# Attention and output-projection schedule rework: K projections split across heads, new homes for late w_o and first FFN weights, LN3 normalisation and transposes rescheduled

A Trainium2 kernel in raw Bass for eight cores, reviewed for correctness before it was run.

## The reference

~~~python
import numpy as np
import jax
import jax.numpy as jnp
def _softmax(x, axis=-1):
    return jax.nn.softmax(x, axis=axis)
def _gelu(x):
    return jax.nn.gelu(x, approximate=True)
def _silu(x):
    return jax.nn.silu(x)
def _sigmoid(x):
    return jax.nn.sigmoid(x)
def _layernorm(x, axis=-1, eps=1e-5):
    m = jnp.mean(x, axis=axis, keepdims=True)
    v = jnp.var(x, axis=axis, keepdims=True)
    return (x - m) / jnp.sqrt(v + eps)
def _scatter_add(tgt, idx, src, axis=0):
    return tgt.at[idx].add(src)
def _segment_sum(src, seg, n):
    return jax.ops.segment_sum(src, seg, n)
kernel_name = 'mk_sandwich_d1_jaxref_2048_1ad3da'
def setup_inputs(seed: int = 0):
    np.random.seed(seed)
    _w = jnp.asarray
    def _L0_attn_setup():
        import jax, jax.numpy as jnp
        import numpy as np
        HIDDEN_DIM = 2048
        NUM_HEADS = 16
        HEAD_DIM = HIDDEN_DIM // NUM_HEADS
        key = jax.random.key(seed)
        ks = jax.random.split(key, 5)
        B, S, D = (1, 2048, HIDDEN_DIM)
        scale = 1.0 / np.sqrt(D)
        return {'x': jax.random.normal(ks[0], (B, S, D), dtype=jnp.float32), 'w_q': jax.random.normal(ks[1], (D, D), dtype=jnp.float32) * scale, 'w_k': jax.random.normal(ks[2], (D, D), dtype=jnp.float32) * scale, 'w_v': jax.random.normal(ks[3], (D, D), dtype=jnp.float32) * scale, 'w_o': jax.random.normal(ks[4], (D, D), dtype=jnp.float32) * scale}
    _L0_attn_in = _L0_attn_setup()
    def _L0_ffn_setup():
        import jax, jax.numpy as jnp
        import numpy as np
        DIM_IN = 2048
        DIM_HIDDEN = 8192
        key = jax.random.key(seed)
        k_x, k_g, k_u, k_d = jax.random.split(key, 4)
        s_in = 1.0 / np.sqrt(DIM_IN)
        s_hid = 1.0 / np.sqrt(DIM_HIDDEN)
        x = jax.random.normal(k_x, (4, 2048, DIM_IN), dtype=jnp.float32)
        w_gate = jax.random.uniform(k_g, (DIM_HIDDEN, DIM_IN), jnp.float32, -s_in, s_in)
        w_up = jax.random.uniform(k_u, (DIM_HIDDEN, DIM_IN), jnp.float32, -s_in, s_in)
        w_down = jax.random.uniform(k_d, (DIM_IN, DIM_HIDDEN), jnp.float32, -s_hid, s_hid)
        return {'x': x, 'w_gate': w_gate, 'w_up': w_up, 'w_down': w_down}
    _L0_ffn_in = _L0_ffn_setup()
    _d = {
        "L0_attn_x": _L0_attn_in["x"],
        "L0_attn_w_q": _L0_attn_in["w_q"],
        "L0_attn_w_k": _L0_attn_in["w_k"],
        "L0_attn_w_v": _L0_attn_in["w_v"],
        "L0_attn_w_o": _L0_attn_in["w_o"],
        "L0_ffn_w_gate": _L0_ffn_in["w_gate"],
        "L0_ffn_w_up": _L0_ffn_in["w_up"],
        "L0_ffn_w_down": _L0_ffn_in["w_down"],
    }
    _x0 = _d["L0_attn_x"]
    _d["L0_attn_x"] = jax.random.normal(jax.random.fold_in(jax.random.key(seed), 1), (4, 2048, 2048), dtype=_x0.dtype)
    del _x0
    return _d
def reference(L0_attn_x, L0_attn_w_q, L0_attn_w_k, L0_attn_w_v, L0_attn_w_o, L0_ffn_w_gate, L0_ffn_w_up, L0_ffn_w_down):
    def _L0_attn_ref(x, w_q, w_k, w_v, w_o):
        import jax, jax.numpy as jnp
        import numpy as np
        HIDDEN_DIM = 2048
        NUM_HEADS = 16
        HEAD_DIM = HIDDEN_DIM // NUM_HEADS
        B, S, D = x.shape
        H, Hd = (NUM_HEADS, HEAD_DIM)
        q = (x @ w_q.T).reshape(B, S, H, Hd)
        k = (x @ w_k.T).reshape(B, S, H, Hd)
        v = (x @ w_v.T).reshape(B, S, H, Hd)
        scale = 1.0 / np.sqrt(Hd).astype(np.float32)
        scores = jnp.einsum('bqhd,bkhd->bhqk', q, k) * scale
        p = jax.nn.softmax(scores, axis=-1)
        o = jnp.einsum('bhqk,bkhd->bqhd', p, v).reshape(B, S, D)
        return o @ w_o.T
    def _L0_ffn_ref(x, w_gate, w_up, w_down):
        import jax, jax.numpy as jnp
        import numpy as np
        DIM_IN = 2048
        DIM_HIDDEN = 8192
        gate = jnp.einsum('bsd,hd->bsh', x, w_gate)
        up = jnp.einsum('bsd,hd->bsh', x, w_up)
        gated = jax.nn.silu(gate) * up
        return jnp.einsum('bsh,dh->bsd', gated, w_down)
    x = L0_attn_x
    x = x + _layernorm(_L0_attn_ref(_layernorm(x, axis=-1), L0_attn_w_q, L0_attn_w_k, L0_attn_w_v, L0_attn_w_o), axis=-1)
    x = x + _layernorm(_L0_ffn_ref(_layernorm(x, axis=-1), L0_ffn_w_gate, L0_ffn_w_up, L0_ffn_w_down), axis=-1)
    return x
~~~

## The kernel before

This version passed the check below.

~~~python
import contextlib
import numpy as np
import concourse.bass as bass
import concourse.mybir as mybir
from concourse.bass_utils import run_bass_kernel_spmd
F32 = mybir.dt.float32
BF16 = mybir.dt.bfloat16
U8 = mybir.dt.uint8
AF = mybir.ActivationFunctionType
ALU = mybir.AluOpType
D = 2048
S = 2048
NQ = 1024
H = 16
NKC = 16
NTC = 16
NQC = 8
NHC = 64
EPS = 1e-5
QK = float(np.float32(1.0) / np.float32(np.sqrt(128.0)))
SH = 3.0
LN1T_O = 0
VT_O = 65536
OT_O = 131072
W_O = 163840
R_O = W_O + 12288
C_O = R_O + 34816
class Ctr:
    __slots__ = ("s", "n")
    def __init__(self, s):
        self.s = s
        self.n = 0
class Buf:
    __slots__ = ("h", "wid")
    def __init__(self, h, wid):
        self.h = h
        self.wid = wid
    def __call__(self, off, *dims):
        return bass.AP(self.h, off, [[self.wid, 128]] + [list(d) for d in dims])
    def r(self, off, n):
        return bass.AP(self.h, off, [[self.wid, 128], [1, n]])
def build_nc():
    nc = bass.Bass("TRN2", target_bir_lowering=False)
    xb = nc.dram_tensor("xb", [S, D], F32, kind="ExternalInput").ap()
    wq = nc.dram_tensor("wq", [H, 128, D], F32, kind="ExternalInput").ap()
    wk = nc.dram_tensor("wk", [H, 128, D], F32, kind="ExternalInput").ap()
    wv = nc.dram_tensor("wv", [4, 4, 128, D], F32, kind="ExternalInput").ap()
    wo = nc.dram_tensor("wo", [NKC, 128, D], F32, kind="ExternalInput").ap()
    wg = nc.dram_tensor("wg", [NHC, 128, D], F32, kind="ExternalInput").ap()
    wu = nc.dram_tensor("wu", [NHC, 128, D], F32, kind="ExternalInput").ap()
    wd = nc.dram_tensor("wd", [4, 16, 128, D], F32, kind="ExternalInput").ap()
    idn = nc.dram_tensor("idn", [128, 128], F32, kind="ExternalInput").ap()
    x2s = nc.dram_tensor("x2s", [NQ, D], F32).ap()
    out = nc.dram_tensor("out", [NQ, D], F32, kind="ExternalOutput").ap()
    es = contextlib.ExitStack()
    def at(name, off, wid, dt):
        with contextlib.ExitStack() as st:
            if off:
                st.enter_context(nc.sbuf_tensor("pad_" + name, [128, off], U8))
            h = st.enter_context(nc.sbuf_tensor(name, [128, wid], dt))
        return Buf(h, wid)
    PS = Buf(es.enter_context(nc.psum_tensor("ps", [128, 4096], F32)), 4096)
    LN1T = at("ln1t", LN1T_O, 32768, BF16)
    VT = at("vt", VT_O, 32768, BF16)
    OT = at("ot", OT_O, 16384, BF16)
    XS = at("xs", OT_O, 6144, F32)
    XN = at("xn", OT_O + 24576, 4096, BF16)
    W = at("w", W_O, 6144, BF16)
    WV = at("wvs", R_O, 16384, BF16)
    KT = at("kt", R_O, 4096, BF16)
    QT = at("qt", R_O + 8192, 2048, BF16)
    PT = at("pt", R_O + 12288, 5120, BF16)
    TA = at("ta", R_O + 22528, 1024, BF16)
    TB = at("tb", R_O + 24576, 1024, BF16)
    RB = at("rb", R_O + 26624, 1024, BF16)
    REC = at("rec", R_O + 28672, 512, F32)
    PVC = at("pvc", R_O + 30720, 1024, F32)
    TC0 = at("tc0", OT_O + 30720, 1024, BF16)
    TC1 = at("tc1", LN1T_O + 49152, 1024, BF16)
    IDENT = at("ident", C_O, 128, BF16)
    ONES = at("ones", C_O + 256, 128, BF16)
    ST = at("st", C_O + 512, 48, F32)
    MV = at("mv", C_O + 704, 8, F32)
    SDV = at("sdv", C_O + 736, 8, F32)
    FS = at("fs", C_O + 768, 192, F32)
    KON = at("kon", C_O + 1536, 2, F32)
    WO = [at("wo0", VT_O, 8192, BF16), at("wo1", VT_O + 16384, 8192, BF16),
          at("wo2", VT_O + 32768, 8192, BF16), at("wo3", LN1T_O, 8192, BF16)]
    XR = at("xr", LN1T_O + 16384, 6144, F32)
    XN3 = at("xn3", LN1T_O + 40960, 4096, BF16)
    TT = at("tt", LN1T_O + 53248, 2048, F32)
    LN3T = at("ln3t", R_O, 16384, BF16)
    WE = [at("we%d" % i, W_O + 4096 * i, 2048, BF16) for i in range(3)]
    WE += [at("we%d" % (3 + i), OT_O + 4096 * i, 2048, BF16) for i in range(3)]
    SIL = at("sil", OT_O + 12288, 2048, F32)
    RING = at("ring", OT_O, 16384, BF16)
    GA = at("ga", VT_O, 32768, BF16)
    GB = at("gb", LN1T_O, 32768, BF16)
    FO = at("fo", R_O, 12288, BF16)
    X2 = [at("x2_0", R_O + 24576, 2048, F32), at("x2_1", W_O, 2048, F32)]
    X2 += [at("x2_%d" % (2 + i), VT_O + 8192 * i, 2048, F32) for i in range(6)]
    def G(hc, off, n):
        return GA.r(1024 * hc + off, n) if hc < 32 else GB.r(1024 * (hc - 32) + off, n)
    def C(name):
        return Ctr(es.enter_context(nc.semaphore(name)))
    ops = {"t": [], "v": [], "s": [], "g": [], "y": []}
    past = {}
    def op(e, f, ctr=None, k=1):
        if ctr is None:
            ops[e].append(f)
            return None
        ctr.n += k
        ops[e].append(lambda eng, f=f, s=ctr.s, k=k: f(eng).then_inc(s, k))
        return ctr, ctr.n
    def wt(e, *toks):
        for tok in toks:
            if tok is None:
                continue
            c, v = tok
            if past.get((e, c), 0) >= v:
                continue
            past[(e, c)] = v
            ops[e].append(lambda eng, s=c.s, v=v: eng.wait_ge(s, v))
    def dma(e, dst, src, ctr):
        return op(e, lambda eng: eng.dma_start(dst, src), ctr, 16)
    def mm(dst, lhsT, rhs, start, stop, ctr=None):
        return op("t", lambda e: e.matmul(dst, lhsT, rhs, start=start, stop=stop), ctr)
    def act(dst, src, fn, ctr, bias=0.0, scale=1.0):
        return op("s", lambda e: e.activation(dst, src, fn, bias=bias, scale=scale), ctr)
    def copy_s(dst, src, ctr):
        return op("s", lambda e: e.activation(dst, src, AF.Copy), ctr)
    def tadd(dst, a, b, ctr):
        def f(e):
            with nc.allow_low_precision("bf16 softmax denominator tree"):
                return e.tensor_tensor(dst, a, b, ALU.add)
        return op("v", f, ctr)
    dI = C("dI")
    vK = C("vK")
    k_ident = dma("g", IDENT.r(0, 128), idn[:, :], dI)
    op("v", lambda e: e.memset(ONES.r(0, 128), 1.0))
    op("v", lambda e: e.memset(KON.r(0, 1), EPS))
    k_const = op("v", lambda e: e.memset(KON.r(1, 1), -SH), vK)
    wt("s", k_const)
    EPSC = KON.r(0, 1)
    NEGSH = KON.r(1, 1)
    dX = [C("dX%d" % i) for i in range(3)]
    dWV = [[C("dWV%d%d" % (i, c)) for c in range(4)] for i in range(2)]
    dW = [C("dW%d" % i) for i in range(3)]
    vB = C("vB")
    vM = C("vM")
    sSD = C("sSD")
    vRS = C("vRS")
    vXN = C("vXN")
    tT = C("tT")
    sT = C("sT")
    tV = C("tV")
    sV = C("sV")
    tG = C("tG")
    x_in, aggr, xnorm, xt_pe, lnt = {}, {}, {}, {}, {}
    bank_free = {b: None for b in range(8)}
    def x_load(tc):
        if tc >= 3:
            wt("y", xnorm[tc - 3])
        x_in[tc] = dma("y", XS.r((tc % 3) * 2048, 2048), xb[tc * 128:(tc + 1) * 128, :], dX[tc % 3])
    def row_aggr(p):
        wt("v", (vB, vB.n))
        return op("v", lambda e: e.bn_aggr(MV.r(p * 2, 2), ST.r(p * 24, 24)), vM)
    def row_rstd(p, tok):
        wt("s", tok)
        sd = act(SDV.r(p * 2, 1), MV.r(p * 2 + 1, 1), AF.Sqrt, sSD, bias=EPSC)
        wt("v", sd)
        rs = op("v", lambda e: e.reciprocal(SDV.r(p * 2 + 1, 1), SDV.r(p * 2, 1)), vRS)
        wt("v", rs)
        return rs
    def x_stats(tc):
        p, sl = tc % 2, tc % 3
        wt("v", x_in[tc], aggr.get(tc - 2))
        for c in range(4):
            op("v", lambda e, c=c: e.bn_stats(ST.r(p * 24 + c * 6, 6), XS.r(sl * 2048 + c * 512, 512)), vB)
        aggr[tc] = row_aggr(p)
    def x_norm(tc):
        p, sl = tc % 2, tc % 3
        row_rstd(p, aggr[tc])
        if tc >= 2:
            wt("v", xt_pe[tc - 2])
        xnorm[tc] = op("v", lambda e: e.tensor_scalar(
            XN.r(p * 2048, 2048), XS.r(sl * 2048, 2048), MV.r(p * 2, 1), SDV.r(p * 2 + 1, 1),
            ALU.subtract, ALU.mult), vXN)
    def x_transpose(tc):
        if tc == 0:
            wt("t", k_ident)
        wt("t", xnorm[tc])
        for q in range(4):
            wt("t", bank_free[q])
            for i in range(4):
                kc = 4 * q + i
                tok = mm(PS.r(q * 512 + i * 128, 128), XN.r((tc % 2) * 2048 + kc * 128, 128),
                         IDENT.r(0, 128), True, True, tT if i == 3 else None)
            wt("s", tok)
            bank_free[q] = copy_s(LN1T(4 * q * 2048 + tc * 128, (2048, 4), (1, 128)),
                                  PS(q * 512, (128, 4), (1, 128)), sT)
        xt_pe[tc] = tok
        lnt[tc] = bank_free[3]
    wv_in = {}
    def wv_load(g):
        for c in range(4):
            if g >= 2:
                wt("g", v_pe[(NTC - 1, g - 2)])
            wv_in[(g, c)] = dma("g", WV.r((g % 2) * 8192 + c * 2048, 2048), wv[g, c, :, :], dWV[g % 2][c])
    v_pe = {}
    v_sb = {}
    v_n = [0]
    def v_proj(tc, g):
        b = 4 + v_n[0] % 4
        v_n[0] += 1
        wt("t", lnt[tc], bank_free[b])
        for kc in range(NKC):
            if kc % 4 == 0:
                wt("t", wv_in[(g, kc // 4)])
            tok = mm(PS.r(b * 512, 512), LN1T.r(kc * 2048 + tc * 128, 128),
                     WV.r((g % 2) * 8192 + kc * 512, 512), kc == 0, kc == NKC - 1,
                     tV if kc == NKC - 1 else None)
        v_pe[(tc, g)] = tok
        wt("s", tok)
        bank_free[b] = v_sb[g] = copy_s(VT.r(g * 8192 + tc * 512, 512), PS.r(b * 512, 512), sV)
    w_in = {}
    w_done = {}
    def w_load(m):
        wt("g", w_done.get(m - 3))
        src = wq if m % 2 == 0 else wk
        w_in[m] = dma("g", W.r((m % 3) * 2048, 2048), src[m // 2, :, :], dW[m % 3])
    for tc in range(3):
        x_load(tc)
    wv_load(0)
    wv_load(1)
    for m in range(3):
        w_load(m)
    x_stats(0)
    x_stats(1)
    x_norm(0)
    x_transpose(0)
    x_load(3)
    x_stats(2)
    x_norm(1)
    for k in range(NTC):
        if k + 4 < NTC:
            x_load(k + 4)
        if k + 3 < NTC:
            x_stats(k + 3)
        if k + 2 < NTC:
            x_norm_later = k + 2
        else:
            x_norm_later = None
        if k == 0:
            x_transpose(1)
        if x_norm_later is not None:
            x_norm(x_norm_later)
        v_proj(k, 0)
        if k + 2 < NTC:
            x_transpose(k + 2)
        if k >= 4:
            v_proj(k - 4, 1)
    wv_load(2)
    for tc in range(12, NTC):
        v_proj(tc, 1)
    wv_load(3)
    for g in (2, 3):
        for tc in range(NTC):
            v_proj(tc, g)
    sG = C("sG")
    tS = C("tS")
    sE = C("sE")
    tPV = C("tPV")
    sPV = C("sPV")
    vT = C("vT")
    vR = C("vR")
    tD = C("tD")
    vRec = C("vRec")
    vO = C("vO")
    tO = C("tO")
    dWO = [C("dWO%d" % i) for i in range(4)]
    k_sb, q_sb = {}, {}
    rot = [0]
    def next_bank():
        rot[0] += 1
        return 6 + (rot[0] - 1) % 2
    def proj_group(h, gi):
        b = next_bank()
        m = 2 * h if gi < 2 else 2 * h + 1
        t0 = 512 * gi if gi < 2 else 512 * (gi - 2)
        for kc in range(NKC):
            if kc == 0:
                wt("t", bank_free[b], w_in[m])
            last = kc == NKC - 1
            tok = mm(PS.r(b * 512, 512), W.r((m % 3) * 2048 + kc * 128, 128),
                     LN1T.r(kc * 2048 + t0, 512), kc == 0, last, tG if last else None)
            if last:
                w_done[m] = tok
                wt("s", tok)
                if gi < 2:
                    dst = QT.r((h % 2) * 1024 + t0, 512)
                else:
                    dst = KT.r((h % 2) * 2048 + t0, 512)
                bank_free[b] = copy_s(dst, PS.r(b * 512, 512), sG)
                if gi < 2:
                    q_sb[(h, gi)] = bank_free[b]
                else:
                    k_sb[(h, gi - 2)] = bank_free[b]
            yield
    exp_tok, pv_tok, tree_tok, sum_tok, pvc_tok, o_tok = {}, {}, {}, {}, {}, {}
    def scores(h, i):
        pr = i % 2
        if i == 0:
            wt("t", q_sb[(h, 0)], q_sb[(h, 1)])
            wt("t", bank_free[0], bank_free[1])
        if i == 1:
            wt("t", bank_free[2], bank_free[3])
        if i % 4 == 0:
            wt("t", k_sb[(h, i // 4)])
        n = 16 * h + i
        if n >= 2:
            wt("t", exp_tok[n - 2])
        for hf in range(2):
            tok = mm(PS.r(pr * 1024 + hf * 512, 512), KT.r((h % 2) * 2048 + i * 128, 128),
                     QT.r((h % 2) * 1024 + hf * 512, 512), True, True, tS if hf else None)
        wt("s", tok)
        if n >= 5:
            wt("s", pv_tok[n - 5], tree_tok[(n - 5) // 2])
        exp_tok[n] = act(PT.r((n % 5) * 1024, 1024), PS.r(pr * 1024, 1024), AF.Exp, sE,
                         bias=NEGSH, scale=QK)
        bank_free[2 * pr] = bank_free[2 * pr + 1] = exp_tok[n]
    def pv(h, i):
        n = 16 * h + i
        if i == 0:
            wt("t", v_sb[h // 4], bank_free[4], bank_free[5])
        wt("t", exp_tok[n])
        for hf in range(2):
            tok = mm(PS.r((4 + hf) * 512, 512), VT.r((h // 4) * 8192 + i * 512 + (h % 4) * 128, 128),
                     PT.r((n % 5) * 1024 + hf * 512, 512), i == 0, i == 15, tPV if hf else None)
        pv_tok[n] = tok
        if i == 15:
            wt("s", tok)
            if h >= 1:
                wt("s", o_tok[(h - 1, 1)])
            pvc_tok[h] = copy_s(PVC.r(0, 1024), PS.r(2048, 1024), sPV)
            bank_free[4] = bank_free[5] = pvc_tok[h]
    def tree(h, i):
        n = 16 * h + i
        r = i // 4
        dst = TA if i % 4 == 1 else TB
        wt("v", exp_tok[n], (vT, vT.n), (vR, vR.n))
        tree_tok[n // 2] = tadd(dst.r(0, 1024), PT.r(((n - 1) % 5) * 1024, 1024),
                                PT.r((n % 5) * 1024, 1024), vT)
        if i % 4 != 3:
            return
        tc = TC0 if h < H - 1 else TC1
        if r == 0 and h == H - 1:
            wt("v", w_done[2 * H - 1])
        wt("v", tree_tok[n // 2])
        part = tadd((tc if r == 0 else TA).r(0, 1024), TA.r(0, 1024), TB.r(0, 1024), vT)
        if r == 0:
            return
        wt("v", part)
        if r == 1 and h >= 1:
            wt("v", den_tok[(h - 1, 1)])
        sum_tok[h] = tadd(RB.r(0, 1024), (tc if r == 1 else RB).r(0, 1024), TA.r(0, 1024), vR)
    den_tok = {}
    def denominators(h, hf, b):
        wt("t", sum_tok[h], bank_free[b])
        den_tok[(h, hf)] = tok = mm(PS.r(b * 512, 512), ONES.r(0, 128), RB.r(hf * 512, 512), True, True, tD)
        wt("v", tok, (vO, vO.n))
        bank_free[b] = rec = op("v", lambda e: e.reciprocal(REC.r(0, 512), PS.r(b * 512, 512)), vRec)
        wt("v", rec, pvc_tok[h])
        o_tok[(h, hf)] = op("v", lambda e: e.tensor_tensor(
            OT.r(h * 1024 + hf * 512, 512), PVC.r(hf * 512, 512), REC.r(0, 512), ALU.mult), vO)
    wo_in = {}
    def wo_load(c, tok):
        wt("g", tok)
        wo_in[c] = dma("g", WO[c](0, (2048, 4), (1, 2048)),
                       bass.AP(wo.tensor, c * 4 * 128 * D, [[D, 128], [128 * D, 4], [1, D]]), dWO[c])
    OB = [6, 7, 2, 3, 4, 5]
    o_pe = {}
    def oproj(n, kc):
        qc, j = n // 4, n % 4
        b = OB[n % 6]
        if kc == 0:
            wt("t", bank_free[b])
        wt("t", wo_in[kc // 4], o_tok[(kc, 0 if qc < 4 else 1)])
        tok = mm(PS.r(b * 512, 512), OT.r(kc * 1024 + qc * 128, 128),
                 WO[kc // 4].r((kc % 4) * 2048 + j * 512, 512), kc == 0, kc == NKC - 1,
                 tO if kc == NKC - 1 else None)
        if kc == NKC - 1:
            o_pe[n] = tok
    for gi in range(6):
        for _ in proj_group(0, gi):
            pass
    FILL = [6, 5, 5, 6, 5, 5, 8, 8, 6, 5, 5, 6, 5, 5, 8, 8]
    for h in range(H):
        if h + 2 < H:
            if h == 0:
                w_load(3)
            w_load(2 * h + 4)
        if h + 1 < H:
            def fill_of(h=h):
                for gi in range(6):
                    for _ in proj_group(h + 1, gi):
                        yield
            fills = FILL
        else:
            def fill_of():
                for n in (0, 1):
                    for kc in range(12):
                        oproj(n, kc)
                        yield
            fills = [2, 2, 2, 2, 2, 1, 1, 0, 1, 1, 1, 1, 2, 2, 2, 2]
        fill = fill_of()
        for i in range(16):
            scores(h, i)
            if h >= 1 and i in (3, 6):
                if h + 1 < H:
                    denominators(h - 1, 0 if i == 3 else 1, next_bank())
                else:
                    denominators(h - 1, 0 if i == 3 else 1, 7)
            for _ in range(fills[i]):
                next(fill, None)
            if i >= 2:
                pv(h, i - 2)
            elif h >= 1:
                pv(h - 1, 14 + i)
            if i % 2:
                tree(h, i)
            if i == 6 and 1 <= h and h + 2 < H:
                w_load(2 * h + 5)
            elif i == 6 and h == 0:
                w_load(5)
            if i == 1 and h in (4, 8, 12):
                wo_load(h // 4 - 1, pv_tok[16 * h - 1])
        next(fill, None)
        if h == H - 2:
            wo_load(3, w_done[2 * H - 1])
    for kc in range(12, 15):
        oproj(0, kc)
    pv(H - 1, 14)
    for kc in range(12, 15):
        oproj(1, kc)
    pv(H - 1, 15)
    for n in (2, 3):
        for kc in range(15):
            oproj(n, kc)
        denominators(H - 1, n - 2, n - 2)
    for n in (4, 5):
        for kc in range(15):
            oproj(n, kc)
    dXR = [C("dXR%d" % i) for i in range(3)]
    dXS = [C("dXS%d" % i) for i in range(3)]
    vP = C("vP")
    sTT = C("sTT")
    vAd = C("vAd")
    vN3 = C("vN3")
    tT3 = C("tT3")
    sT3 = C("sT3")
    dWE = [C("dWE%d" % i) for i in range(6)]
    xr_in, x2_st, n3_tok, t3_pe, add_tok = {}, {}, {}, {}, {}
    ln3 = {}
    def xr_load(qc):
        sl = qc % 3
        if qc >= 3:
            wt("y", x2_st[qc - 3], n3_tok[qc - 3])
        else:
            wt("y", w_done[2 * H - 1])
        xr_in[qc] = dma("y", XR.r(sl * 2048, 2048), xb[qc * 128:(qc + 1) * 128, :], dXR[sl])
    def o_stats(n):
        b = OB[n % 6]
        wt("v", o_pe[n])
        op("v", lambda e: e.bn_stats(ST.r((n % 4) * 6, 6), PS.r(b * 512, 512)), vB)
    def o_chain(qc):
        sl, p = qc % 3, qc % 2
        rs = row_rstd(0, row_aggr(0))
        nm = op("v", lambda e: e.tensor_scalar(MV.r(4, 1), MV.r(0, 1), SDV.r(1, 1), -1.0, ALU.mult, ALU.mult), vP)
        wt("s", nm)
        tt = []
        for j in range(4):
            n = 4 * qc + j
            wt("s", add_tok.get((qc - 1, j)))
            b = OB[n % 6]
            tt.append(act(TT.r(j * 512, 512), PS.r(b * 512, 512), AF.Identity, sTT,
                          bias=MV.r(4, 1), scale=SDV.r(1, 1)))
            bank_free[b] = tt[-1]
        wt("v", xr_in[qc])
        def add(j):
            wt("v", tt[j])
            o = sl * 2048 + j * 512
            add_tok[(qc, j)] = op("v", lambda e: e.tensor_tensor(
                XR.r(o, 512), XR.r(o, 512), TT.r(j * 512, 512), ALU.add), vAd)
        def stats(j):
            wt("v", add_tok[(qc, j)])
            op("v", lambda e: e.bn_stats(ST.r(24 + j * 6, 6), XR.r(sl * 2048 + j * 512, 512)), vB)
        add(0)
        add(1)
        stats(0)
        add(2)
        stats(1)
        add(3)
        stats(2)
        stats(3)
        wt("y", add_tok[(qc, 3)])
        x2_st[qc] = dma("y", x2s[qc * 128:(qc + 1) * 128, :], XR.r(sl * 2048, 2048), dXS[sl])
        row_rstd(1, row_aggr(1))
        if qc >= 2:
            wt("v", t3_pe[qc - 2])
        n3_tok[qc] = op("v", lambda e: e.tensor_scalar(
            XN3.r(p * 2048, 2048), XR.r(sl * 2048, 2048), MV.r(2, 1), SDV.r(3, 1),
            ALU.subtract, ALU.mult), vN3)
        if qc + 3 < NQC:
            xr_load(qc + 3)
    def t3(qc, q):
        b = q % 2
        wt("t", n3_tok[qc], bank_free[b])
        for i in range(4):
            kc = 4 * q + i
            tok = mm(PS.r(b * 512 + i * 128, 128), XN3.r((qc % 2) * 2048 + kc * 128, 128),
                     IDENT.r(0, 128), True, True, tT3 if i == 3 else None)
        t3_pe[qc] = tok
        wt("s", tok)
        bank_free[b] = copy_s(LN3T(4 * q * 1024 + qc * 128, (1024, 4), (1, 128)),
                              PS(b * 512, (128, 4), (1, 128)), sT3)
        ln3[qc] = bank_free[b]
    we_in, we_done = {}, {}
    def we_load(m, tok=None):
        wt("g", tok, we_done.get(m - 6))
        src = wg if m % 2 == 0 else wu
        we_in[m] = dma("g", WE[m % 6].r(0, 2048), src[m // 2, :, :], dWE[m % 6])
    for qc in range(3):
        xr_load(qc)
    for m in range(3):
        we_load(m, w_done[2 * H - 1])
    for n in range(6):
        oproj(n, 15)
        o_stats(n)
        if n == 3:
            o_chain(0)
    for n in range(6, 4 * NQC):
        qc, j = n // 4, n % 4
        if qc >= 2:
            t3(qc - 2, j)
        for kc in range(NKC):
            oproj(n, kc)
        o_stats(n)
        if j == 3:
            o_chain(qc)
    for m in range(3, 6):
        we_load(m, o_pe[4 * NQC - 1])
    tE = C("tE")
    sS = C("sS")
    vG = C("vG")
    e_n = [0]
    sil_free = {}
    e_pe = [None]
    def eproj(hc, kind, hf, banks):
        m = 2 * hc + kind
        b = banks[e_n[0] % len(banks)]
        e_n[0] += 1
        wt("t", we_in[m], bank_free[b], ln3[4 * hf + 3])
        for kc in range(NKC):
            last = kc == NKC - 1
            tok = mm(PS.r(b * 512, 512), WE[m % 6].r(kc * 128, 128),
                     LN3T.r(kc * 1024 + hf * 512, 512), kc == 0, last, tE if last else None)
        we_done[m] = e_pe[0] = tok
        return b, tok
    def gated(hc, hf, gb, ub):
        sl = (2 * hc + hf) % 4
        wt("s", gb[1], sil_free.get(sl))
        bank_free[gb[0]] = sil = act(SIL.r(sl * 512, 512), PS.r(gb[0] * 512, 512), AF.Silu, sS)
        wt("v", ub[1], sil)
        bank_free[ub[0]] = sil_free[sl] = op("v", lambda e: e.tensor_tensor(
            G(hc, hf * 512, 512), SIL.r(sl * 512, 512), PS.r(ub[0] * 512, 512), ALU.mult), vG)
        return sil_free[sl]
    B6 = [2, 3, 4, 5, 6, 7]
    B8 = [0, 1, 2, 3, 4, 5, 6, 7]
    tq = 0
    for hf in range(2):
        for hc in range(3):
            gb = eproj(hc, 0, hf, B6)
            if hf == 0 and hc < 2:
                t3(6, tq)
                tq += 1
            ub = eproj(hc, 1, hf, B6)
            if hf == 0 and hc < 2:
                t3(6, tq)
                tq += 1
            gated(hc, hf, gb, ub)
        if hf == 0:
            for q in range(4):
                t3(7, q)
    for m in range(6, 12):
        we_load(m)
    e_n[0] = 0
    for hc in range(3, NHC):
        if hc == 32:
            for qc in range(NQC):
                wt("v", x2_st[qc])
        gbs = [eproj(hc, 0, hf, B8) for hf in range(2)]
        ubs = [eproj(hc, 1, hf, B8) for hf in range(2)]
        for hf in range(2):
            g_tok = gated(hc, hf, gbs[hf], ubs[hf])
        for m in (2 * hc + 6, 2 * hc + 7):
            if m < 2 * NHC:
                we_load(m)
    dRG = [C("dRG%d" % i) for i in range(8)]
    dX2s = [C("dY%d" % i) for i in range(NQC)]
    dO = [C("dO%d" % i) for i in range(NQC)]
    tF = C("tF")
    tFq = C("tFq")
    sF = C("sF")
    vF = C("vF")
    sX = C("sX")
    vY = C("vY")
    SLOT = [5, 6, 7, 0, 1, 2, 3, 4]
    ring_in, ring_done = {}, {}
    def ring_load(n):
        if n < 3:
            wt("g", o_pe[4 * NQC - 1])
        elif n < 8:
            wt("g", e_pe[0], g_tok)
        else:
            wt("g", ring_done[n - 8])
        ring_in[n] = dma("g", RING.r(SLOT[n % 8] * 2048, 2048), wd[n // 16, n % 16, :, :], dRG[n % 8])
    def x2_load(qc, tok):
        wt("y", tok, x2_st[qc])
        return dma("y", X2[qc].r(0, 2048), x2s[qc * 128:(qc + 1) * 128, :], dX2s[qc])
    for n in range(8):
        ring_load(n)
    x2_in = {0: x2_load(0, e_pe[0]), 1: x2_load(1, e_pe[0])}
    def fmm(j, n, i, qc, ctr=None):
        hc = 4 * (n % 16) + i
        return mm(PS.r(qc * 512, 512), G(hc, qc * 128, 128), RING.r(SLOT[n % 8] * 2048 + i * 512, 512),
                  hc == 0, hc == NHC - 1, ctr)
    for j in range(4):
        X = 2 if j < 3 else 6
        for q in range(16 - X):
            n = 16 * j + q
            wt("t", ring_in[n])
            for i in range(4):
                for qc in range(NQC):
                    if q == 0 and i == 0:
                        wt("t", bank_free[qc])
                        if j == 0 and qc == 0:
                            wt("t", g_tok)
                    tok = fmm(j, n, i, qc, tFq if (i == 3 and qc == NQC - 1) else None)
            ring_done[n] = tok
            if n + 8 < 64:
                ring_load(n + 8)
            if j == 3 and q in (3, 5):
                for qc in ((2, 3, 4, 5) if q == 3 else (6, 7)):
                    x2_in[qc] = x2_load(qc, tok)
        for q in range(16 - X, 16):
            wt("t", ring_in[16 * j + q])
        for qc in range(NQC):
            for q in range(16 - X, 16):
                n = 16 * j + q
                for i in range(4):
                    end = q == 15 and i == 3
                    tok = fmm(j, n, i, qc, tF if end else (tFq if qc == NQC - 1 and i == 3 else None))
                if qc == NQC - 1:
                    ring_done[n] = tok
            done = tok
            wt("v", done)
            st = op("v", lambda e, qc=qc, j=j: e.bn_stats(FS.r(qc * 24 + j * 6, 6), PS.r(qc * 512, 512)), vB)
            if j < 3:
                wt("s", st)
                bank_free[qc] = copy_s(FO.r(qc * 1536 + j * 512, 512), PS.r(qc * 512, 512), sF)
                continue
            p = qc % 2
            wt("v", st)
            ag = op("v", lambda e, qc=qc, p=p: e.bn_aggr(MV.r(p * 2, 2), FS.r(qc * 24, 24)), vM)
            row_rstd(p, ag)
            nm = op("v", lambda e, p=p: e.tensor_scalar(
                MV.r(4 + p, 1), MV.r(p * 2, 1), SDV.r(p * 2 + 1, 1), -1.0, ALU.mult, ALU.mult), vP)
            wt("s", nm, x2_in[qc])
            halves = [(1536, 512), (0, 768), (768, 768)]
            xs = [act(X2[qc].r(o, w), X2[qc].r(o, w), AF.Identity, sX, bias=MV.r(4 + p, 1)) for o, w in halves]
            wt("v", (sF, sF.n))
            for (o, w), t in zip(halves, xs):
                wt("v", t)
                src = PS.r(qc * 512, 512) if o == 1536 else FO.r(qc * 1536 + o, w)
                y_tok = op("v", lambda e, o=o, w=w, src=src, p=p, qc=qc: e.scalar_tensor_tensor(
                    X2[qc].r(o, w), src, SDV.r(p * 2 + 1, 1), X2[qc].r(o, w), ALU.mult, ALU.add), vY)
            wt("y", y_tok)
            dma("y", out[qc * 128:(qc + 1) * 128, :], X2[qc].r(0, 2048), dO[qc])
        if j < 3:
            for n in (16 * j + 14, 16 * j + 15):
                ring_load(n + 8)
    for qc in range(NQC):
        wt("y", (dO[qc], 16))
    with nc.Block() as block:
        @block.tensor
        def _(eng):
            for f in ops["t"]:
                f(eng)
        @block.vector
        def _(eng):
            for f in ops["v"]:
                f(eng)
        @block.scalar
        def _(eng):
            for f in ops["s"]:
                f(eng)
        @block.gpsimd
        def _(eng):
            for f in ops["g"]:
                f(eng)
        @block.sync
        def _(eng):
            for f in ops["y"]:
                f(eng)
    es.close()
    return nc
_NC_CACHE = [None]
def _layouts(w_q, w_k, w_v, w_o, w_gate, w_up, w_down):
    def rows(wm, n):
        return np.ascontiguousarray(wm.reshape(n, 128, NKC, 128).transpose(0, 3, 2, 1)).reshape(n, 128, D)
    wv_t = np.ascontiguousarray(
        w_v.reshape(4, 512, 4, 4, 128).transpose(0, 2, 4, 3, 1)).reshape(4, 4, 128, D)
    wo_t = np.ascontiguousarray(w_o.reshape(D, NKC, 128).transpose(1, 2, 0))
    wd_t = np.ascontiguousarray(
        w_down.reshape(4, 512, 16, 4, 128).transpose(0, 2, 4, 3, 1)).reshape(4, 16, 128, D)
    return rows(w_q, H), rows(w_k, H), wv_t, wo_t, rows(w_gate, NHC), rows(w_up, NHC), wd_t
def kernel(L0_attn_x, L0_attn_w_q, L0_attn_w_k, L0_attn_w_v, L0_attn_w_o,
           L0_ffn_w_gate, L0_ffn_w_up, L0_ffn_w_down):
    x = np.asarray(L0_attn_x, dtype=np.float32)
    wq_t, wk_t, wv_t, wo_t, wg_t, wu_t, wd_t = _layouts(
        np.asarray(L0_attn_w_q, np.float32), np.asarray(L0_attn_w_k, np.float32),
        np.asarray(L0_attn_w_v, np.float32), np.asarray(L0_attn_w_o, np.float32),
        np.asarray(L0_ffn_w_gate, np.float32), np.asarray(L0_ffn_w_up, np.float32),
        np.asarray(L0_ffn_w_down, np.float32))
    if _NC_CACHE[0] is None:
        _NC_CACHE[0] = build_nc()
    nc = _NC_CACHE[0]
    shared = {"wq": wq_t, "wk": wk_t, "wv": wv_t, "wo": wo_t, "wg": wg_t, "wu": wu_t, "wd": wd_t,
              "idn": np.eye(128, dtype=np.float32)}
    in_maps = []
    for core in range(8):
        b, half = core // 2, core % 2
        own = x[b, half * NQ:(half + 1) * NQ, :]
        oth = x[b, (1 - half) * NQ:(2 - half) * NQ, :]
        m = dict(shared)
        m["xb"] = np.ascontiguousarray(np.concatenate([own, oth], axis=0))
        in_maps.append(m)
    res = run_bass_kernel_spmd(nc, in_maps, core_ids=list(range(8)))
    full = np.empty((4, S, D), np.float32)
    for core in range(8):
        b, half = core // 2, core % 2
        full[b, half * NQ:(half + 1) * NQ, :] = res.results[core]["out"]
    return full
~~~

## The change

The change keeps TensorE evenly fed by spreading the Q/K projections across head boundaries, so that each head runs the last two K groups of its own head and the first four groups of the next. The last four w_o chunks go into W slots as these fall free, plus one strip of the dead LN1T. The first three FFN weight tiles get their own LN1T space, so six more can load once the output projection ends. LN3's normalise step moves out of `o_chain` into `o_norm`, emitted two output tiles later, and its transposes are handed out one per output tile from a queue so that TensorE does not wait for VectorE.

~~~diff
--- before.py
+++ after.py
@@ -75,24 +75,26 @@
     RB = at("rb", R_O + 26624, 1024, BF16)
     REC = at("rec", R_O + 28672, 512, F32)
     PVC = at("pvc", R_O + 30720, 1024, F32)
     TC0 = at("tc0", OT_O + 30720, 1024, BF16)
-    TC1 = at("tc1", LN1T_O + 49152, 1024, BF16)
     IDENT = at("ident", C_O, 128, BF16)
     ONES = at("ones", C_O + 256, 128, BF16)
     ST = at("st", C_O + 512, 48, F32)
     MV = at("mv", C_O + 704, 8, F32)
     SDV = at("sdv", C_O + 736, 8, F32)
     FS = at("fs", C_O + 768, 192, F32)
     KON = at("kon", C_O + 1536, 2, F32)
     WO = [at("wo0", VT_O, 8192, BF16), at("wo1", VT_O + 16384, 8192, BF16),
-          at("wo2", VT_O + 32768, 8192, BF16), at("wo3", LN1T_O, 8192, BF16)]
+          at("wo2", VT_O + 32768, 8192, BF16)]
+    WOL = [at("wo12", W_O + 8192, 2048, BF16), at("wo13", W_O, 2048, BF16),
+           at("wo14", LN1T_O + 12288, 2048, BF16), at("wo15", W_O + 4096, 2048, BF16)]
     XR = at("xr", LN1T_O + 16384, 6144, F32)
     XN3 = at("xn3", LN1T_O + 40960, 4096, BF16)
     TT = at("tt", LN1T_O + 53248, 2048, F32)
     LN3T = at("ln3t", R_O, 16384, BF16)
     WE = [at("we%d" % i, W_O + 4096 * i, 2048, BF16) for i in range(3)]
     WE += [at("we%d" % (3 + i), OT_O + 4096 * i, 2048, BF16) for i in range(3)]
+    WX = [at("wx%d" % i, LN1T_O + 4096 * i, 2048, BF16) for i in range(3)]
     SIL = at("sil", OT_O + 12288, 2048, F32)
     RING = at("ring", OT_O, 16384, BF16)
     GA = at("ga", VT_O, 32768, BF16)
     GB = at("gb", LN1T_O, 32768, BF16)
@@ -277,9 +279,9 @@
     tD = C("tD")
     vRec = C("vRec")
     vO = C("vO")
     tO = C("tO")
-    dWO = [C("dWO%d" % i) for i in range(4)]
+    dWO = [C("dWO%d" % i) for i in range(7)]
     k_sb, q_sb = {}, {}
     rot = [0]
     def next_bank():
         rot[0] += 1
@@ -352,19 +354,16 @@
         tree_tok[n // 2] = tadd(dst.r(0, 1024), PT.r(((n - 1) % 5) * 1024, 1024),
                                 PT.r((n % 5) * 1024, 1024), vT)
         if i % 4 != 3:
             return
-        tc = TC0 if h < H - 1 else TC1
-        if r == 0 and h == H - 1:
-            wt("v", w_done[2 * H - 1])
         wt("v", tree_tok[n // 2])
-        part = tadd((tc if r == 0 else TA).r(0, 1024), TA.r(0, 1024), TB.r(0, 1024), vT)
+        part = tadd((TC0 if r == 0 else TA).r(0, 1024), TA.r(0, 1024), TB.r(0, 1024), vT)
         if r == 0:
             return
         wt("v", part)
         if r == 1 and h >= 1:
             wt("v", den_tok[(h - 1, 1)])
-        sum_tok[h] = tadd(RB.r(0, 1024), (tc if r == 1 else RB).r(0, 1024), TA.r(0, 1024), vR)
+        sum_tok[h] = tadd(RB.r(0, 1024), (TC0 if r == 1 else RB).r(0, 1024), TA.r(0, 1024), vR)
     den_tok = {}
     def denominators(h, hf, b):
         wt("t", sum_tok[h], bank_free[b])
         den_tok[(h, hf)] = tok = mm(PS.r(b * 512, 512), ONES.r(0, 128), RB.r(hf * 512, 512), True, True, tD)
@@ -377,81 +376,84 @@
     def wo_load(c, tok):
         wt("g", tok)
         wo_in[c] = dma("g", WO[c](0, (2048, 4), (1, 2048)),
                        bass.AP(wo.tensor, c * 4 * 128 * D, [[D, 128], [128 * D, 4], [1, D]]), dWO[c])
-    OB = [6, 7, 2, 3, 4, 5]
+    def wo_last(kc, tok):
+        wt("g", tok)
+        wo_in[kc] = dma("g", WOL[kc - 12].r(0, 2048), wo[kc, :, :], dWO[kc - 9])
+    def wo_at(kc, j):
+        return WO[kc // 4].r((kc % 4) * 2048 + j * 512, 512) if kc < 12 else WOL[kc - 12].r(j * 512, 512)
     o_pe = {}
+    def o_bank(n):
+        if n in (6, 7):
+            return n - 6
+        return [6, 7, 2, 3, 4, 5][(n if n < 6 else n - 8) % 6]
     def oproj(n, kc):
         qc, j = n // 4, n % 4
-        b = OB[n % 6]
+        b = o_bank(n)
         if kc == 0:
             wt("t", bank_free[b])
-        wt("t", wo_in[kc // 4], o_tok[(kc, 0 if qc < 4 else 1)])
+        wt("t", wo_in[kc // 4 if kc < 12 else kc], o_tok[(kc, 0 if qc < 4 else 1)])
         tok = mm(PS.r(b * 512, 512), OT.r(kc * 1024 + qc * 128, 128),
-                 WO[kc // 4].r((kc % 4) * 2048 + j * 512, 512), kc == 0, kc == NKC - 1,
+                 wo_at(kc, j), kc == 0, kc == NKC - 1,
                  tO if kc == NKC - 1 else None)
         if kc == NKC - 1:
             o_pe[n] = tok
-    for gi in range(6):
+    for gi in range(4):
         for _ in proj_group(0, gi):
             pass
-    FILL = [6, 5, 5, 6, 5, 5, 8, 8, 6, 5, 5, 6, 5, 5, 8, 8]
+    w_load(3)
+    def fill_of(h):
+        for hh, gi in ((h, 4), (h, 5), (h + 1, 0), (h + 1, 1), (h + 1, 2), (h + 1, 3)):
+            if hh == H:
+                break
+            yield from proj_group(hh, gi)
+            if gi == 5 and h + 2 < H:
+                w_load(2 * h + 4)
+            if gi == 1 and h + 2 < H:
+                w_load(2 * h + 5)
+            if gi == 5 and h == H - 2:
+                wo_last(12, w_done[2 * h + 1])
+            if gi == 1 and h == H - 2:
+                wo_last(13, w_done[2 * h + 2])
+            if gi == 5 and h == H - 1:
+                wo_last(14, w_done[2 * h + 1])
+                wo_last(15, w_done[2 * h + 1])
+        if h == H - 1:
+            for n in (0, 1):
+                for kc in range(14):
+                    oproj(n, kc)
+                    yield
+    FILL = [6, 6, 6, 6, 6, 6, 6, 6, 6, 6, 6, 6, 6, 6, 6, 6]
+    LASTFILL = [4, 4, 4, 4, 4, 4, 4, 4, 3, 4, 3, 4, 3, 4, 3, 4]
     for h in range(H):
-        if h + 2 < H:
-            if h == 0:
-                w_load(3)
-            w_load(2 * h + 4)
-        if h + 1 < H:
-            def fill_of(h=h):
-                for gi in range(6):
-                    for _ in proj_group(h + 1, gi):
-                        yield
-            fills = FILL
-        else:
-            def fill_of():
-                for n in (0, 1):
-                    for kc in range(12):
-                        oproj(n, kc)
-                        yield
-            fills = [2, 2, 2, 2, 2, 1, 1, 0, 1, 1, 1, 1, 2, 2, 2, 2]
-        fill = fill_of()
+        fills = FILL if h < H - 1 else LASTFILL
+        fill = fill_of(h)
         for i in range(16):
             scores(h, i)
             if h >= 1 and i in (3, 6):
-                if h + 1 < H:
-                    denominators(h - 1, 0 if i == 3 else 1, next_bank())
-                else:
-                    denominators(h - 1, 0 if i == 3 else 1, 7)
+                denominators(h - 1, 0 if i == 3 else 1, next_bank())
             for _ in range(fills[i]):
                 next(fill, None)
             if i >= 2:
                 pv(h, i - 2)
             elif h >= 1:
                 pv(h - 1, 14 + i)
             if i % 2:
                 tree(h, i)
-            if i == 6 and 1 <= h and h + 2 < H:
-                w_load(2 * h + 5)
-            elif i == 6 and h == 0:
-                w_load(5)
             if i == 1 and h in (4, 8, 12):
                 wo_load(h // 4 - 1, pv_tok[16 * h - 1])
         next(fill, None)
-        if h == H - 2:
-            wo_load(3, w_done[2 * H - 1])
-    for kc in range(12, 15):
-        oproj(0, kc)
+    oproj(0, 14)
     pv(H - 1, 14)
-    for kc in range(12, 15):
-        oproj(1, kc)
+    oproj(1, 14)
     pv(H - 1, 15)
     for n in (2, 3):
         for kc in range(15):
             oproj(n, kc)
         denominators(H - 1, n - 2, n - 2)
-    for n in (4, 5):
-        for kc in range(15):
-            oproj(n, kc)
+    for kc in range(15):
+        oproj(4, kc)
     dXR = [C("dXR%d" % i) for i in range(3)]
     dXS = [C("dXS%d" % i) for i in range(3)]
     vP = C("vP")
     sTT = C("sTT")
@@ -469,9 +471,9 @@
         else:
             wt("y", w_done[2 * H - 1])
         xr_in[qc] = dma("y", XR.r(sl * 2048, 2048), xb[qc * 128:(qc + 1) * 128, :], dXR[sl])
     def o_stats(n):
-        b = OB[n % 6]
+        b = o_bank(n)
         wt("v", o_pe[n])
         op("v", lambda e: e.bn_stats(ST.r((n % 4) * 6, 6), PS.r(b * 512, 512)), vB)
     def o_chain(qc):
         sl, p = qc % 3, qc % 2
@@ -481,9 +483,9 @@
         tt = []
         for j in range(4):
             n = 4 * qc + j
             wt("s", add_tok.get((qc - 1, j)))
-            b = OB[n % 6]
+            b = o_bank(n)
             tt.append(act(TT.r(j * 512, 512), PS.r(b * 512, 512), AF.Identity, sTT,
                           bias=MV.r(4, 1), scale=SDV.r(1, 1)))
             bank_free[b] = tt[-1]
         wt("v", xr_in[qc])
@@ -504,8 +506,10 @@
         stats(2)
         stats(3)
         wt("y", add_tok[(qc, 3)])
         x2_st[qc] = dma("y", x2s[qc * 128:(qc + 1) * 128, :], XR.r(sl * 2048, 2048), dXS[sl])
+    def o_norm(qc):
+        sl, p = qc % 3, qc % 2
         row_rstd(1, row_aggr(1))
         if qc >= 2:
             wt("v", t3_pe[qc - 2])
         n3_tok[qc] = op("v", lambda e: e.tensor_scalar(
@@ -525,31 +529,37 @@
         bank_free[b] = copy_s(LN3T(4 * q * 1024 + qc * 128, (1024, 4), (1, 128)),
                               PS(b * 512, (128, 4), (1, 128)), sT3)
         ln3[qc] = bank_free[b]
     we_in, we_done = {}, {}
+    def we_buf(m):
+        return WX[m] if m < 3 else WE[m % 6]
     def we_load(m, tok=None):
-        wt("g", tok, we_done.get(m - 6))
+        wt("g", tok, we_done.get(m - 6) if m >= 9 else None)
         src = wg if m % 2 == 0 else wu
-        we_in[m] = dma("g", WE[m % 6].r(0, 2048), src[m // 2, :, :], dWE[m % 6])
+        we_in[m] = dma("g", we_buf(m).r(0, 2048), src[m // 2, :, :], dWE[m % 6])
     for qc in range(3):
         xr_load(qc)
     for m in range(3):
         we_load(m, w_done[2 * H - 1])
-    for n in range(6):
+    for n in range(5):
         oproj(n, 15)
         o_stats(n)
         if n == 3:
             o_chain(0)
-    for n in range(6, 4 * NQC):
+    t3_at = [(qc, q) for qc in range(NQC) for q in range(4)]
+    for n in range(5, 4 * NQC):
         qc, j = n // 4, n % 4
-        if qc >= 2:
-            t3(qc - 2, j)
+        if n >= 10:
+            t3(*t3_at.pop(0))
         for kc in range(NKC):
             oproj(n, kc)
         o_stats(n)
+        if j == 1:
+            o_norm(qc - 1)
         if j == 3:
             o_chain(qc)
-    for m in range(3, 6):
+    o_norm(NQC - 1)
+    for m in range(3, 9):
         we_load(m, o_pe[4 * NQC - 1])
     tE = C("tE")
     sS = C("sS")
     vG = C("vG")
@@ -562,9 +572,9 @@
         e_n[0] += 1
         wt("t", we_in[m], bank_free[b], ln3[4 * hf + 3])
         for kc in range(NKC):
             last = kc == NKC - 1
-            tok = mm(PS.r(b * 512, 512), WE[m % 6].r(kc * 128, 128),
+            tok = mm(PS.r(b * 512, 512), we_buf(m).r(kc * 128, 128),
                      LN3T.r(kc * 1024 + hf * 512, 512), kc == 0, last, tE if last else None)
         we_done[m] = e_pe[0] = tok
         return b, tok
     def gated(hc, hf, gb, ub):
@@ -576,24 +586,23 @@
             G(hc, hf * 512, 512), SIL.r(sl * 512, 512), PS.r(ub[0] * 512, 512), ALU.mult), vG)
         return sil_free[sl]
     B6 = [2, 3, 4, 5, 6, 7]
     B8 = [0, 1, 2, 3, 4, 5, 6, 7]
-    tq = 0
     for hf in range(2):
         for hc in range(3):
+            if hf == 0 and hc:
+                t3(*t3_at.pop(0))
             gb = eproj(hc, 0, hf, B6)
-            if hf == 0 and hc < 2:
-                t3(6, tq)
-                tq += 1
+            if hf == 0:
+                t3(*t3_at.pop(0))
             ub = eproj(hc, 1, hf, B6)
-            if hf == 0 and hc < 2:
-                t3(6, tq)
-                tq += 1
+            if hf == 0:
+                t3(*t3_at.pop(0))
             gated(hc, hf, gb, ub)
         if hf == 0:
-            for q in range(4):
-                t3(7, q)
-    for m in range(6, 12):
+            while t3_at:
+                t3(*t3_at.pop(0))
+    for m in range(9, 12):
         we_load(m)
     e_n[0] = 0
     for hc in range(3, NHC):
         if hc == 32:
~~~

## The check

The check is the build for the chip, then a run in the instruction-level simulator with its race detector on. The run must end, and the outputs must be finite and agree with the reference within bounds. The ways it can end:

A. it passes
B. a data race: two accesses to the same memory (SBUF, PSUM or DRAM) that nothing orders, a PSUM bank conflict among them
C. a semaphore race: a wait that different increments can meet, or an increment or clear that is not ordered with a wait and can change what the wait sees
D. deadlock or hang: instructions wait on each other for ever, whether the build finds the cycle, the simulator stops, or the run times out
E. NaN or inf turns up in an output or on the way
F. wrong values: finite, but they differ from the reference by more than the check allows
G. a read of memory that was never written or still holds another tile's data, or an access out of bounds
H. the build refuses the kernel: no space, an operand or instruction that the hardware rules do not allow, or a check of the builder such as low-precision accumulation
I. the chip stops the program with an error

## The review, before the run

**XN3 (least trusted).** `o_norm(qc)` writes XN3 slot `qc % 2` on VectorE, and `t3(qc, q)` reads that slot on TensorE in four quarters. The only guard on reuse is `wt("v", t3_pe[qc - 2])`, which takes whatever token is in the dictionary when the line is emitted. It therefore protects the slot only if `t3(qc-2, 3)` has already been emitted.

- Pops happen at `if n >= 10: t3(*t3_at.pop(0))`, one per n.
- n=10..13 gives block 0, 14..17 block 1, 18..21 block 2, 22..25 block 3 and 26..29 block 4. n=30 and 31 give (5,0) and (5,1).
- `o_norm(2)` is emitted at n=13, just after `t3(0,3)`. `o_norm(3)` at 17, `o_norm(4)` at 21, `o_norm(5)` at 25 and `o_norm(6)` at 29 fit equally exactly.
- `o_norm(NQC - 1)` follows the loop, where the pattern would place it at n=33. At that point `t3_pe[5]` is the token of `t3(5,1)`.
- `t3(5,2)` and `t3(5,3)` are emitted later, after `eproj(0,0,0)` and `eproj(0,1,0)`.

So `o_norm(7)` may overwrite XN3 slot 1 while chunks kc 8..15 of block 5 are still unread. The late transposes wait for `n3_tok[5]`, a bank token from ScalarE and the eproj inputs. None of these follows `n3_tok[7]`, and VectorE waits for no later TensorE token. The two accesses are unordered in both directions.

Timing does not hide it. `eproj(0,0,0)` waits for bank 2, which `o_chain(7)`'s first activation frees, and then runs 16 matmuls. The normalise runs after four activations, the adds, the stats and a square root. `t3(5,3)`, behind a second eproj, probably reads block 7's rows. The old code emitted all of block 5 by n=31, so its guard was complete.

**dWE semaphores (second doubt).** Nine weight tiles can now be outstanding on six semaphores. `we_load(6)` reuses `dWE[0]` and waits only for `o_pe[31]`; `we_done.get(m - 6) if m >= 9 else None` drops the old ordering. Nothing has waited for tile 0's load by then, so the wait for 16 could be met by mixed increments from both DMAs. The Trainium skill's "DMA: Bandwidth & Descriptors" warns of exactly this. Tile 0 was issued much earlier and should have landed. Tile 6 is fourth in a batch of 1 MiB source reads, so its increments probably come after the XN3 conflict.

**Checked and found safe.**
- W slots: `w_load(2h+4)` follows `w_done[2h+1]`, and `w_load(2h+5)` follows `w_done[2h+2]`. Every m in 0..31 is loaded before use.
- WOL: wo12, wo13 and wo15 take slots 2, 0 and 1 after `w_done[29]`, `[30]` and `[31]`. wo14 occupies LN1T bytes 12288..16384, between WX and XR, after the last LN1T reader.
- Fill counts: 6×16=96 equals six groups. The last head has 32+28=60, and LASTFILL sums to 60.
- K chunks: `k_sb[(h,2)]` and `k_sb[(h,3)]` are emitted before i=8 and i=12, the last head included.
- Banks 6/7: denominators fall at 18 and 36 fills, in different groups, so they never take the active bank. In the last head the groups use 6 and the denominators 7.
- Banks 0/1: n=6 and 7 wait for the denominators' reciprocals. `t3` at n=10 waits for `o_chain(1)`.
- TC0 on head 15: it aliases OT's head 15, which is written only after `sum_tok[15]`.
- ST, MV, SDV: `o_norm(qc-1)` comes before `o_chain(qc)`, so halves 0 and 1 do not mix.
- XR: the reload still waits for `x2_st` and `n3_tok`.
- WE[0..5]: loaded after `o_pe[31]`, past all readers of WOL and OT.
- GB over WX: written from hc=32, long after the reads.
- Queues: no wait cycle found. Shapes, dtypes and numerics are unchanged.

Chances: A 3%, B 80%, C 9%, D 1%, E 1%, F 4%, G 1%, H 1%, I 0%.
Forecast: B

## The result

The version failed with a semaphore race.

~~~text
SemaphoreRace: Pool (I-15830) increments semaphore 156:dWE0 from 16 to 32 and is not ordered after PE (I-5194)'s wait for it >= 16, which can be met by Pool (I-15823) (incremented it to 16) and also by this update: on hardware the wait may pass after either.
~~~

## The repair

A later version passed the same check. Against the failing version:

~~~diff
--- before.py
+++ after.py
@@ -88,7 +88,7 @@
     WOL = [at("wo12", W_O + 8192, 2048, BF16), at("wo13", W_O, 2048, BF16),
            at("wo14", LN1T_O + 12288, 2048, BF16), at("wo15", W_O + 4096, 2048, BF16)]
     XR = at("xr", LN1T_O + 16384, 6144, F32)
-    XN3 = at("xn3", LN1T_O + 40960, 4096, BF16)
+    XN3 = at("xn3", LN1T_O + 40960, 6144, BF16)
     TT = at("tt", LN1T_O + 53248, 2048, F32)
     LN3T = at("ln3t", R_O, 16384, BF16)
     WE = [at("we%d" % i, W_O + 4096 * i, 2048, BF16) for i in range(3)]
@@ -461,7 +461,7 @@
     vN3 = C("vN3")
     tT3 = C("tT3")
     sT3 = C("sT3")
-    dWE = [C("dWE%d" % i) for i in range(6)]
+    dWE = [C("dWE%d" % i) for i in range(9)]
     xr_in, x2_st, n3_tok, t3_pe, add_tok = {}, {}, {}, {}, {}
     ln3 = {}
     def xr_load(qc):
@@ -508,12 +508,12 @@
         wt("y", add_tok[(qc, 3)])
         x2_st[qc] = dma("y", x2s[qc * 128:(qc + 1) * 128, :], XR.r(sl * 2048, 2048), dXS[sl])
     def o_norm(qc):
-        sl, p = qc % 3, qc % 2
+        sl = qc % 3
         row_rstd(1, row_aggr(1))
-        if qc >= 2:
-            wt("v", t3_pe[qc - 2])
+        if qc >= 3:
+            wt("v", t3_pe[qc - 3])
         n3_tok[qc] = op("v", lambda e: e.tensor_scalar(
-            XN3.r(p * 2048, 2048), XR.r(sl * 2048, 2048), MV.r(2, 1), SDV.r(3, 1),
+            XN3.r(sl * 2048, 2048), XR.r(sl * 2048, 2048), MV.r(2, 1), SDV.r(3, 1),
             ALU.subtract, ALU.mult), vN3)
         if qc + 3 < NQC:
             xr_load(qc + 3)
@@ -522,7 +522,7 @@
         wt("t", n3_tok[qc], bank_free[b])
         for i in range(4):
             kc = 4 * q + i
-            tok = mm(PS.r(b * 512 + i * 128, 128), XN3.r((qc % 2) * 2048 + kc * 128, 128),
+            tok = mm(PS.r(b * 512 + i * 128, 128), XN3.r((qc % 3) * 2048 + kc * 128, 128),
                      IDENT.r(0, 128), True, True, tT3 if i == 3 else None)
         t3_pe[qc] = tok
         wt("s", tok)
@@ -535,7 +535,7 @@
     def we_load(m, tok=None):
         wt("g", tok, we_done.get(m - 6) if m >= 9 else None)
         src = wg if m % 2 == 0 else wu
-        we_in[m] = dma("g", we_buf(m).r(0, 2048), src[m // 2, :, :], dWE[m % 6])
+        we_in[m] = dma("g", we_buf(m).r(0, 2048), src[m // 2, :, :], dWE[m if m < 3 else 3 + m % 6])
     for qc in range(3):
         xr_load(qc)
     for m in range(3):
~~~

## Which parts matter

Each of these was run through the same check:

- only the part of the repair at lines 511 to 516 (from `sl, p = qc % 3, qc % 2`) of the failing version: was refused by the build ("AssertionError: TensorScalarPtr output 0 (xn3) accesses 128 partitions starting at partition 1; an SBUF/PSUM operand of a non-DMA instruction must start at partition 0 (up to 128 partitions), 64 (up to 64) or 32 or 96 (up to 32) /   line 709, in build_nc: @block.vector /   line 712, in _: f(eng)")
- only the part of the repair at lines 525 to 525 (from `tok = mm(PS.r(b * 512 + i * 128, 128), XN3.r((qc % 2) * 2048 + kc * 12`) of the failing version: was refused by the build ("AssertionError: matmul: rhs (identity, for transpose()) starts at SBUF partition 0 and lhsT (in_, for transpose()) at 1; the moving and stationary operands must start at the same partition (the compiler back end fails NEFF generation with "Matmult's Fmap and Weight must start at the same partition index in SB"); slice rhs from the partitions lhsT occupies /   line 746, in kernel: _NC_CACHE[0] = build_nc() /   line 705, in build_nc: @block.tensor")
- only the part of the repair at lines 538 to 538 (from `we_in[m] = dma("g", we_buf(m).r(0, 2048), src[m // 2, :, :], dWE[m % 6`) of the failing version: was refused by the build ("IndexError: list index out of range /   line 746, in kernel: _NC_CACHE[0] = build_nc() /   line 562, in build_nc: we_load(m, o_pe[4 * NQC - 1])")
- the repair without its part at lines 91 to 91 (from `XN3 = at("xn3", LN1T_O + 40960, 4096, BF16)`) of the failing version: was refused by the build ("AssertionError: matmul: rhs (identity, for transpose()) starts at SBUF partition 0 and lhsT (in_, for transpose()) at 1; the moving and stationary operands must start at the same partition (the compiler back end fails NEFF generation with "Matmult's Fmap and Weight must start at the same partition index in SB"); slice rhs from the partitions lhsT occupies /   line 746, in kernel: _NC_CACHE[0] = build_nc() /   line 705, in build_nc: @block.tensor")
- the repair without its part at lines 464 to 464 (from `dWE = [C("dWE%d" % i) for i in range(6)]`) of the failing version: was refused by the build ("IndexError: list index out of range /   line 746, in kernel: _NC_CACHE[0] = build_nc() /   line 562, in build_nc: we_load(m, o_pe[4 * NQC - 1])")
- the repair without its part at lines 511 to 516 (from `sl, p = qc % 3, qc % 2`) of the failing version: read memory that it had not written, or went out of bounds ("RuntimeError: Attempt to read data for sbuf tensor xn3 (id: 68) accessed memory that's potentially conflicting with /   - ln1t (line 60, ")

## Why

**The fault.** The DMA semaphore array has six entries, indexed by `dWE[m % 6]`. Weight tiles 0 and 6 therefore share `dWE[0]`, as do 1 and 7, and 2 and 8. In the version before, `we_load(6)` was emitted after the `eproj` calls of the first three `hc` trips. Its `we_done.get(m - 6)` was then a TensorE token, later than TensorE's wait for tile 0, so the second increment was ordered after that wait.

The change gives tiles 0 to 2 their own storage in `WX` and widens the early batch to `for m in range(3, 9):` with `we_load(m, o_pe[4 * NQC - 1])`. That loop stands before the first `eproj`. At that point `we_done` is empty, so even without `if m >= 9 else None` no token for tile 0 would exist. Storage for the nine tiles is separate, but their semaphores are not.

**The message.** On Pool, tile 0's load needs no new wait, because `wo_last(14, ...)` has already waited for the same `w_done[31]`. The Pool stream is then load 0, load 1, load 2, one wait for `o_pe[31]`, and loads 3, 4, 5, 6. Load 6 is the seventh instruction after load 0, and 15823 + 7 = 15830, which agrees with the tool.

TensorE waits for `dWE0` at 16 only in `eproj(0, 0, 0)`; `past` removes the repeat for `hf == 1`. That wait comes after `o_pe[31]` in TensorE's order. Pool needs only `o_pe[31]`, so the increment from 16 to 32 may come before the wait passes. Sixteen counts then no longer mean tile 0's counts.

**The repair.** `dWE` grows to nine and the index becomes `dWE[m if m < 3 else 3 + m % 6]`. Tiles 0 to 2 use semaphores 0 to 2 once each. Tiles 3, 4 and 5 use 6, 7 and 8; tiles 6, 7 and 8 use 3, 4 and 5. The first reuse is tile 9 on semaphore 6, after tile 3. From m = 9 on, the load waits for `we_done[m - 6]`, which is set by then and lies behind TensorE's wait for that tile. This is a cure, not a silencing of the check. The two lines belong together: the index alone was refused with `IndexError: list index out of range`.

**The other three parts** (`XN3` width, `o_norm`, `t3`) do not touch `dWE`. By the code they remove a separate hazard. After the loop, `o_norm(7)` guarded slot 1 with `t3_pe[5]`, which then named `t3(5, 1)`, while `t3(5, 2)` and `t3(5, 3)` were still to be emitted. With three slots it waits for `t3_pe[4]`, which is complete at n = 29. The new width ends at byte 40960 + 12288 = 53248, exactly where `TT` begins.

**What the runs leave open.** Five of the six partial versions were refused by the build. The sixth had the `dWE` pair but not the `o_norm` part. It stopped on a read of `xn3`: `t3` first reads slot `2 % 3` at n = 18, a slot that the old `o_norm` never writes. That is before tile 6 is loaded, so this run says nothing about the semaphore. The `dWE` pair alone was not run, and neither was a buildable version with only the three XN3 parts. Whether the XN3 hazard would have been reported as a data race is therefore not shown, and neither is how narrowly the semaphore report came first.

## On a chip

The fault could do harm in principle: the Trainium skill's "DMA: Bandwidth & Descriptors" says that two DMAs in flight on one semaphore can satisfy a wait with mixed engine completions, so TensorE could read a partly landed tile. By the code, the 432 matmuls of n = 5 to 31 separate the two loads, so tile 0 has very probably landed by then, but nothing guarantees it. No chip run is shown.

## The review in hindsight

The review named the cause under "dWE semaphores (second doubt)": nine tiles on six semaphores, `we_load(6)` bound only to `o_pe[31]`, and a wait for 16 that mixed increments could meet. It chose B instead, with C at 9%.

The step that went wrong was "Tile 6 is fourth in a batch of 1 MiB source reads, so its increments probably come after the XN3 conflict." No time was worked out for either chain. Both start at `o_pe[31]`. On Pool only three loads are issued between that wait and tile 6. The XN3 conflict needs four activations, adds, statistics and two square roots on one side; on the other it needs one projection before `t3(5, 2)`, the first exposed read, and a second before `t3(5, 3)`. The code left the order open, so a gap of 80% to 9% had no support. The remark that tile 0 "should have landed" was also no reason to discount it, since the checker asks for an ordering.

One detail was imprecise. It blamed `we_done.get(m - 6) if m >= 9 else None` for dropping the order, but `we_done` is empty at that call; moving the loads ahead of `eproj` is what removed it.

The XN3 reasoning agrees with the code, and the repair changes those lines, but no run isolates that hazard.

## What to carry to other kernels

When a prefetch is deepened by adding buffers, count the semaphores as well: where the consumer's wait counts only the earlier load, as here, each in-flight slot needs its own, or an ordered reuse, for instance one that is ordered after the consumer's wait on the earlier load. Check that a guard looked up in a Python dictionary exists, and is the final token, at the point where the line is emitted. When two hazards are found, the likelihood that a DMA has landed does not clear a shared semaphore where the consumer's wait counts only the earlier load; only an ordering does.
